# Two-layer RGCN with residual layer norm in raw Bass: sorted-edge segmented scan, gather and scatter-add, and a dense node path interleaved on five engines

A Trainium2 kernel in raw Bass, reviewed for correctness before it was run.

## The reference

~~~python
import numpy as np
import jax
import jax.numpy as jnp
def _softmax(x, axis=-1):
    return jax.nn.softmax(x, axis=axis)
def _gelu(x):
    return jax.nn.gelu(x, approximate=True)
def _silu(x):
    return jax.nn.silu(x)
def _sigmoid(x):
    return jax.nn.sigmoid(x)
def _layernorm(x, axis=-1, eps=1e-05):
    m = jnp.mean(x, axis=axis, keepdims=True)
    v = jnp.var(x, axis=axis, keepdims=True)
    return (x - m) / jnp.sqrt(v + eps)
def _scatter_add(tgt, idx, src, axis=0):
    return tgt.at[idx].add(src)
def _segment_sum(src, seg, n):
    return jax.ops.segment_sum(src, seg, n)
kernel_name = 'mk_gnn_resnorm_d1_gnn_r32_7e2069'
def setup_inputs(seed: int=0):
    np.random.seed(seed)
    _w = jnp.asarray
    def _rec_inputs():
        import jax
        import jax.numpy as jnp
        _gk = jax.random.key(seed)
        x = -1.785e-05 + 0.08841 * jax.random.normal(jax.random.fold_in(_gk, 1), (50000, 128), jnp.float32)
        src = jax.random.randint(jax.random.fold_in(_gk, 2), (25000,), 0, 50000, jnp.int32)
        dst = jnp.minimum((50000 * jax.random.uniform(jax.random.fold_in(_gk, 3), (25000,)) ** 2.0).astype(jnp.int32), 49999)
        _o = jnp.argsort(dst, stable=True)
        src = src[_o]
        dst = dst[_o]
        edge_type_16 = jax.random.randint(jax.random.fold_in(_gk, 12), (25000,), 0, 16, jnp.int32)
        return (x, src, dst, edge_type_16)
    x, src, dst, edge_type_16 = _rec_inputs()
    def _L0_gnn_setup():
        import jax, jax.numpy as jnp
        import numpy as np
        N_ENT = 50000
        N_REL = 16
        N_BASES = 8
        H_DIM = 128
        N_EDGES = 25000
        def _rgcn_layer(h, src, dst, rel, basis, w_comp, loop_w, bias):
            W = jnp.einsum('rb,bio->rio', w_comp, basis)
            seg = dst.astype(jnp.int32) * N_REL + rel.astype(jnp.int32)
            agg = jax.ops.segment_sum(h[src], seg, num_segments=N_ENT * N_REL)
            agg = agg.reshape(N_ENT, N_REL, -1)
            msg = jnp.einsum('nri,rio->no', agg, W)
            out = msg + h @ loop_w + bias
            return jax.nn.relu(out)
        key = jax.random.key(seed)
        ks = jax.random.split(key, 12)
        s = 1.0 / np.sqrt(H_DIM)
        inp = {'entity_emb': jax.random.normal(ks[0], (N_ENT, H_DIM), jnp.float32) * s, 'basis1': jax.random.normal(ks[1], (N_BASES, H_DIM, H_DIM), jnp.float32) * s, 'w_comp1': jax.random.normal(ks[2], (N_REL, N_BASES), jnp.float32) * (1.0 / np.sqrt(N_BASES)), 'loop_w1': jax.random.normal(ks[3], (H_DIM, H_DIM), jnp.float32) * s, 'bias1': jnp.zeros((H_DIM,), jnp.float32), 'basis2': jax.random.normal(ks[4], (N_BASES, H_DIM, H_DIM), jnp.float32) * s, 'w_comp2': jax.random.normal(ks[5], (N_REL, N_BASES), jnp.float32) * (1.0 / np.sqrt(N_BASES)), 'loop_w2': jax.random.normal(ks[6], (H_DIM, H_DIM), jnp.float32) * s, 'bias2': jnp.zeros((H_DIM,), jnp.float32), 'src': jax.random.randint(ks[7], (N_EDGES,), 0, N_ENT, jnp.int32), 'dst': jax.random.randint(ks[8], (N_EDGES,), 0, N_ENT, jnp.int32), 'rel_type': jax.random.randint(ks[9], (N_EDGES,), 0, N_REL, jnp.int32)}
        return inp
    _L0_gnn_all = _L0_gnn_setup()
    _L0_gnn_in = {k: v for k, v in _L0_gnn_all.items() if k in ('basis1', 'w_comp1', 'loop_w1', 'bias1', 'basis2', 'w_comp2', 'loop_w2', 'bias2')}
    del _L0_gnn_all
    return {'x': x, 'src': src, 'dst': dst, 'edge_type_16': edge_type_16, 'L0_gnn_basis1': _L0_gnn_in['basis1'], 'L0_gnn_w_comp1': _L0_gnn_in['w_comp1'], 'L0_gnn_loop_w1': _L0_gnn_in['loop_w1'], 'L0_gnn_bias1': _L0_gnn_in['bias1'], 'L0_gnn_basis2': _L0_gnn_in['basis2'], 'L0_gnn_w_comp2': _L0_gnn_in['w_comp2'], 'L0_gnn_loop_w2': _L0_gnn_in['loop_w2'], 'L0_gnn_bias2': _L0_gnn_in['bias2']}
def reference(x, src, dst, edge_type_16, L0_gnn_basis1, L0_gnn_w_comp1, L0_gnn_loop_w1, L0_gnn_bias1, L0_gnn_basis2, L0_gnn_w_comp2, L0_gnn_loop_w2, L0_gnn_bias2):
    import jax
    import jax.numpy as jnp
    def _L0_gnn_ref(entity_emb, basis1, w_comp1, loop_w1, bias1, basis2, w_comp2, loop_w2, bias2, src, dst, rel_type):
        import jax, jax.numpy as jnp
        import numpy as np
        N_ENT = 50000
        N_REL = 16
        N_BASES = 8
        H_DIM = 128
        N_EDGES = 25000
        def _rgcn_layer(h, src, dst, rel, basis, w_comp, loop_w, bias):
            W = jnp.einsum('rb,bio->rio', w_comp, basis)
            seg = dst.astype(jnp.int32) * N_REL + rel.astype(jnp.int32)
            agg = jax.ops.segment_sum(h[src], seg, num_segments=N_ENT * N_REL)
            agg = agg.reshape(N_ENT, N_REL, -1)
            msg = jnp.einsum('nri,rio->no', agg, W)
            out = msg + h @ loop_w + bias
            return jax.nn.relu(out)
        h = _rgcn_layer(entity_emb, src, dst, rel_type, basis1, w_comp1, loop_w1, bias1)
        h = _rgcn_layer(h, src, dst, rel_type, basis2, w_comp2, loop_w2, bias2)
        return h
    x = _layernorm(x + _L0_gnn_ref(x, L0_gnn_basis1, L0_gnn_w_comp1, L0_gnn_loop_w1, L0_gnn_bias1, L0_gnn_basis2, L0_gnn_w_comp2, L0_gnn_loop_w2, L0_gnn_bias2, src, dst, edge_type_16), axis=-1)
    return x
_drawn_inputs = setup_inputs
def setup_inputs(seed=0):
    import zlib
    import numpy as np
    out = dict(_drawn_inputs(seed))
    spreads = {'L0_gnn_bias1': (0.0, 0.1), 'L0_gnn_bias2': (0.0, 0.1)}
    factors = {}
    for name, (base, spread) in spreads.items():
        noise = np.random.default_rng([zlib.crc32(name.encode()), seed]).standard_normal(out[name].shape)
        drawn = base * np.exp(spread * noise) if base else spread * noise
        out[name] = jnp.asarray(drawn.astype(out[name].dtype))
    for name, factor in factors.items():
        out[name] = (out[name] * factor).astype(out[name].dtype)
    return out
~~~

## The kernel

A first version; none has passed the check yet.

The kernel computes both relational layers by gathering source rows in 196 chunks of 128 edges, multiplying each chunk by the eight bases, and mixing the products with per-edge coefficients. Because the edges are sorted by `dst`, a segmented scan sums each run, and only the last edge of a run is scatter-added into its node row; every other lane goes to a private dummy row. The dense product `h @ loop_w` for 48 blocks of 1024 nodes plus a tail is interleaved with the edge pipeline and stored before the scatters begin. A final triple-buffered pass applies the ReLU, the residual and the layer norm.

~~~python
from contextlib import ExitStack
import concourse.bass as bass
from concourse import mybir
F32 = mybir.dt.float32
BF16 = mybir.dt.bfloat16
I32 = mybir.dt.int32
ALU = mybir.AluOpType
ACT = mybir.ActivationFunctionType
AX = mybir.AxisListType
P = 128
N = 50000
E = 25000
D = 128
NREL = 16
NB = 8
CH = -(-E // P)
U = 4
TURNS = CH // U
FULL = E // P
REST = E - FULL * P
HALF1 = FULL - P
J = 8
Q = 4
BLK = J * P
NBLK = N // BLK
TAILQ = (N - NBLK * BLK) // P
TAIL = N - NBLK * BLK - TAILQ * P
NBUF = 2
DTURNS = NBLK // U
HALVES = 2 * NBLK + 2
SC = 14
DUMMY = 2 * N
ROWS = DUMMY + SC * P
FJ = 10
FBLK = FJ * P
FN = N // FBLK
FBUF = 3
EPS = 1e-5
def build_rgcn(nc, x, src, dst, rel, basis1, w_comp1, loop_w1, bias1,
               basis2, w_comp2, loop_w2, bias2, out):
    ctx = ExitStack()
    with ctx:
        def sb(name, shape, dt=F32):
            return ctx.enter_context(nc.sbuf_tensor(name, shape, dt))
        def ps(name, shape):
            return ctx.enter_context(nc.psum_tensor(name, shape, F32))
        def sem(name):
            return ctx.enter_context(nc.semaphore(name))
        nodes = nc.dram_tensor("nodes", (ROWS, D), F32).ap()
        same_d = nc.dram_tensor("same_d", (CH * P,), BF16).ap()
        sums = sb("sums", [P, CH, D])
        same = sb("same", [P, CH * P], BF16)
        coef = [sb(f"coef{l}", [P, CH, NB]) for l in range(2)]
        src_i = sb("src_i", [P, CH], I32)
        put_i = [sb(f"put_i{l}", [P, CH], I32) for l in range(2)]
        dst_f = sb("dst_f", [P, CH])
        last_f = sb("last_f", [P, CH])
        rel_f = sb("rel_f", [P, CH])
        basis = [sb(f"basis{l}", [P, NB, D]) for l in range(2)]
        loop_w = [sb(f"loop_w{l}", [P, D]) for l in range(2)]
        ident = sb("ident", [P, P])
        bias1_c = sb("bias1_c", [P, 1])
        bias2_b = sb("bias2_b", [P, D])
        w_b = [sb(f"w_b{l}", [P, NREL * NB]) for l in range(2)]
        rel_no = sb("rel_no", [P, NREL])
        unsorted_i = sb("unsorted_i", [1, 1], I32)
        xin = sb("xin", [P, NBUF, J, D])
        yout = sb("yout", [P, NBUF, J, D])
        stage = sb("stage", [P, 2, D])
        gT = sb("gT", [P, 2, P])
        msg = sb("msg", [P, 2, D])
        run = sb("run", [P, 2, P])
        xT = sb("xT", [P, 2, Q * P])
        def scratch(first, chunks):
            return sums[:, first:first + chunks, :]
        raw = {k: scratch(CH - 20 + 2 * i, 2).bitcast(I32) for i, k in enumerate(("src", "dst", "nxt", "prv", "rel"))}
        val = {k: scratch(CH - 10 + 2 * i, 2) for i, k in enumerate(("src", "dst", "last", "rel"))}
        bigger = scratch(CH - 2, 2)
        dummy_i = sums[:, CH - 22:CH - 20, :].rearrange("p a d -> p (a d)")[:, 0:CH].bitcast(I32)
        away = sums[:, CH - 24:CH - 22, :].rearrange("p a d -> p (a d)")[:, 0:CH]
        same_h = sums[:, CH - 25, :].bitcast(BF16).rearrange("p (a d) -> p a d", a=2)
        zeros = scratch(CH - 39, SC)
        eq = [scratch(CH - 45, 4).rearrange("p (s a) d -> p s (a d)", s=2)[:, :, 0:CH],
              yout[:, :, :, :].rearrange("p s j d -> p s (j d)")[:, :, 0:CH]]
        rel_no_i = sums[:, CH - 46, 32:32 + NREL].bitcast(I32)
        ones_c = sums[:, CH - 46, 64:65]
        worst = sums[:, CH - 46, 65:66]
        ps_g = ps("ps_g", [P, 4, P])
        ps_m = ps("ps_m", [P, 4, P])
        ps_x = ps("ps_x", [P, Q * P])
        ps_y = ps("ps_y", [P, Q * D])
        ps_b = [ps(f"ps_b{s}", [P, NB, D]) for s in range(2)]
        cleared = sem("cleared")
        idx_in = sem("idx_in")
        weights_in = sem("weights_in")
        ident_ok = sem("ident_ok")
        iota_ok = sem("iota_ok")
        vdone = sem("vdone")
        setup_t = sem("setup_t")
        idx_ok = sem("idx_ok")
        coef_ok = sem("coef_ok")
        same_w = sem("same_w")
        same_in = sem("same_in")
        zero_w = sem("zero_w")
        gathered = [sem(f"gathered{u}") for u in range(U)]
        staged = sem("staged")
        gt_made = sem("gt_made")
        gt_moved = sem("gt_moved")
        based = sem("based")
        msg_made = sem("msg_made")
        msg_t = sem("msg_t")
        scanned = sem("scanned")
        run_t = sem("run_t")
        summed = sem("summed")
        linked = sem("linked")
        halved = sem("halved")
        x_in = [sem(f"x_in{b}") for b in range(NBUF)]
        xt_made = sem("xt_made")
        xt_moved = sem("xt_moved")
        y_made = sem("y_made")
        y_moved = sem("y_moved")
        y_out = [sem(f"y_out{b}") for b in range(NBUF)]
        put = [sem(f"put{u}") for u in range(SC)]
        f_in = [sem(f"f_in{b}") for b in range(FBUF)]
        f_sum = sem("f_sum")
        f_stat = sem("f_stat")
        f_var = sem("f_var")
        f_std = sem("f_std")
        f_norm = sem("f_norm")
        f_done = sem("f_done")
        f_out = [sem(f"f_out{b}") for b in range(FBUF)]
        def y_total(b, l):
            return 16 * (NBLK // NBUF + 2 * (b == 0)) * (l + 1)
        def put_total(u, l):
            return 16 * (l + 1) * (CH // SC)
        def node_block(k, l):
            t = x if l == 0 else nodes
            return t[bass.ds(k * BLK, BLK), :].rearrange("(p j) d -> p j d", j=J)
        def wait(eng, s, v):
            if not isinstance(v, int) or v > 0:
                eng.wait_ge(s, v)
        def final_tiles(b):
            h = sums[:, 20 * b:20 * b + FJ, :]
            xx = sums[:, 20 * b + FJ:20 * b + 2 * FJ, :]
            return h, xx
        def last_load(sp):
            def load(k, b):
                h, xx = final_tiles(b)
                sp.dma_start(h, nodes[bass.ds(k * FBLK + N, FBLK), :].rearrange("(p j) d -> p j d", j=FJ)).then_inc(f_in[b], 16)
                sp.dma_start(xx, x[bass.ds(k * FBLK, FBLK), :].rearrange("(p j) d -> p j d", j=FJ)).then_inc(f_in[b], 16)
            def store(k, b):
                h, xx = final_tiles(b)
                sp.wait_ge(f_done, k + 1)
                sp.dma_start(out[bass.ds(k * FBLK, FBLK), :].rearrange("(p j) d -> p j d", j=FJ), xx).then_inc(f_out[b], 16)
            for b in range(FBUF):
                load(b, b)
            with sp.Fori(0, FN // FBUF - 1) as r:
                for b in range(FBUF):
                    store(r * FBUF + b, b)
                    sp.wait_ge(f_out[b], r * 16 + 16)
                    load(r * FBUF + (b + FBUF), b)
            for b in range(FBUF):
                store(FN - FBUF + b, b)
            h, xx = final_tiles(0)
            sp.wait_ge(f_out[0], 16 * (FN // FBUF))
            sp.dma_start(h[0:TAIL, 0, :], nodes[2 * N - TAIL:2 * N, :]).then_inc(f_in[0], 16)
            sp.dma_start(xx[0:TAIL, 0, :], x[N - TAIL:N, :]).then_inc(f_in[0], 16)
            sp.wait_ge(f_done, FN + 1)
            sp.dma_start(out[N - TAIL:N, :], xx[0:TAIL, 0, :]).then_inc(f_out[0], 16)
            for b in range(FBUF):
                sp.wait_ge(f_out[b], 16 * (FN // FBUF + (b == 0)))
        def stage_stats(dve):
            small = sums[:, 100, :]
            return {
                "bn": [sums[:, 102 + b, 0:6 * FJ].rearrange("p (j s) -> p j s", s=6) for b in range(FBUF)],
                "s": [sums[:, 106 + b, 0:FJ] for b in range(FBUF)],
                "d": [sums[:, 106 + b, 16:16 + FJ] for b in range(FBUF)],
                "q": [sums[:, 106 + b, 32:32 + FJ] for b in range(FBUF)],
                "v": [sums[:, 106 + b, 48:48 + FJ] for b in range(FBUF)],
                "r": [sums[:, 106 + b, 64:64 + FJ] for b in range(FBUF)],
                "o": [sums[:, 106 + b, 80:80 + FJ] for b in range(FBUF)],
            }
        def last_vector(dve, f):
            def add_rows(k, b, rows, nj, turn):
                h, xx = final_tiles(b)
                dve.wait_ge(f_in[b], turn * 32 + 32)
                hv, xv = (a[0:rows, 0:nj, :].rearrange("p j d -> p (j d)") for a in (h, xx))
                nc.vector.scalar_tensor_tensor(out=hv, in0=hv, scalar=0.0, in1=xv,
                                               op0=ALU.max, op1=ALU.add).then_inc(f_sum, 1)
                dve.wait_ge(f_sum, k + 1)
                for j in range(nj):
                    i = nc.vector.bn_stats(f["bn"][b][0:rows, j, :], h[0:rows, j, :])
                i.then_inc(f_stat, 1)
            def var(k, b, rows, nj):
                g = {n: f[n][b][0:rows, 0:nj] for n in "sdqvro"}
                bn = f["bn"][b][0:rows, 0:nj, :]
                dve.wait_ge(f_stat, k + 1)
                nc.vector.tensor_tensor(g["s"], bn[:, :, 1], bn[:, :, 4], ALU.add)
                nc.vector.tensor_tensor(g["d"], bn[:, :, 1], bn[:, :, 4], ALU.subtract)
                nc.vector.tensor_tensor(g["q"], bn[:, :, 2], bn[:, :, 5], ALU.add).then_inc(f_var, 1)
                dve.wait_ge(f_var, k * 4 + 1)
                nc.vector.tensor_tensor(g["d"], g["d"], g["d"], ALU.mult)
                nc.vector.tensor_scalar(g["q"], g["q"], 1.0 / D, EPS, ALU.mult, ALU.add).then_inc(f_var, 1)
                dve.wait_ge(f_var, k * 4 + 2)
                nc.vector.scalar_tensor_tensor(out=g["v"], in0=g["d"], scalar=0.25, in1=g["q"],
                                               op0=ALU.mult, op1=ALU.add).then_inc(f_var, 1)
            def scale(k, b, rows, nj):
                g = {n: f[n][b][0:rows, 0:nj] for n in "sdqvro"}
                dve.wait_ge(f_std, k + 1)
                nc.vector.reciprocal(g["r"], g["q"]).then_inc(f_var, 1)
                dve.wait_ge(f_var, k * 4 + 4)
                nc.vector.scalar_tensor_tensor(out=g["o"], in0=g["s"], scalar=-0.5, in1=g["r"],
                                               op0=ALU.mult, op1=ALU.mult).then_inc(f_norm, 1)
            def one(k, b, turn, rows=P, nj=FJ):
                add_rows(k, b, rows, nj, turn)
                var(k, b, rows, nj)
                scale(k, b, rows, nj)
            with dve.Fori(0, FN // FBUF) as r:
                for b in range(FBUF):
                    one(r * FBUF + b, b, r)
            one(FN, 0, FN // FBUF, TAIL, 1)
        block = ctx.enter_context(nc.Block())
        @block.sync
        def _(sp):
            def load_edges(tile, a, shift):
                cut = P * P + shift
                if shift < 0:
                    sp.dma_start(tile[0:1, 0, 1:P], a[0:P - 1].rearrange("(p j) -> p j", p=1)).then_inc(idx_in, 16)
                    sp.dma_start(tile[1:P, 0, :], a[P - 1:cut].rearrange("(p j) -> p j", j=P)).then_inc(idx_in, 16)
                else:
                    sp.dma_start(tile[:, 0, :], a[shift:cut].rearrange("(p j) -> p j", j=P)).then_inc(idx_in, 16)
                end = cut + HALF1 * P
                left = min(REST, E - end)
                sp.dma_start(tile[0:HALF1, 1, :], a[cut:end].rearrange("(p j) -> p j", j=P)).then_inc(idx_in, 16)
                sp.dma_start(tile[HALF1:HALF1 + 1, 1, 0:left],
                             a[end:end + left].rearrange("(p j) -> p j", p=1)).then_inc(idx_in, 16)
            sp.wait_ge(cleared, 1)
            load_edges(raw["src"], src, 0)
            load_edges(raw["dst"], dst, 0)
            load_edges(raw["nxt"], dst, 1)
            load_edges(raw["prv"], dst, -1)
            load_edges(raw["rel"], rel, 0)
            sp.dma_start(w_b[0][:, :], w_comp1.rearrange("r b -> (r b)").partition_broadcast(P)).then_inc(weights_in, 16)
            sp.dma_start(w_b[1][:, :], w_comp2.rearrange("r b -> (r b)").partition_broadcast(P)).then_inc(weights_in, 16)
            sp.dma_start(basis[0][:, :, :], basis1.rearrange("b i o -> i b o")).then_inc(weights_in, 16)
            sp.dma_start(basis[1][:, :, :], basis2.rearrange("b i o -> i b o")).then_inc(weights_in, 16)
            sp.dma_start(loop_w[0][:, :], loop_w1).then_inc(weights_in, 16)
            sp.dma_start(loop_w[1][:, :], loop_w2).then_inc(weights_in, 16)
            sp.dma_start(bias1_c[:, :], bias1.rearrange("(p a) -> p a", a=1)).then_inc(weights_in, 16)
            sp.dma_start(bias2_b[:, :], bias2.partition_broadcast(P)).then_inc(weights_in, 16)
            sp.dma_start(nodes[DUMMY:ROWS, :].rearrange("(s p) d -> p s d", p=P), zeros[:, :, :]).then_inc(zero_w, 16)
            sp.wait_ge(same_w, 1)
            sp.dma_start(same_d[0:P * P].rearrange("(p j) -> p j", j=P), same_h[:, 0, :]).then_inc(same_w, 16)
            sp.dma_start(same_d[P * P:CH * P].rearrange("(p j) -> p j", j=P), same_h[0:CH - P, 1, :]).then_inc(same_w, 16)
            sp.wait_ge(same_w, 33)
            sp.dma_start(same[:, :], same_d.partition_broadcast(P)).then_inc(same_in, 16)
            for l in range(2):
                if l == 1:
                    for u in range(SC):
                        sp.wait_ge(put[u], put_total(u, 0))
                for b in range(NBUF):
                    sp.dma_start(xin[:, b, :, :], node_block(b, l)).then_inc(x_in[b], 16)
                h0 = l * HALVES
                def move_block(k, b, more):
                    if more:
                        sp.wait_ge(xt_made, k * 2 + (h0 + 2))
                        sp.dma_start(xin[:, b, :, :], node_block(k + NBUF, l)).then_inc(x_in[b], 16)
                    sp.wait_ge(y_moved, k * 2 + (h0 + 2))
                    sp.dma_start(nodes[bass.ds(k * BLK + l * N, BLK), :].rearrange("(p j) d -> p j d", j=J),
                                 yout[:, b, :, :]).then_inc(y_out[b], 16)
                with sp.Fori(0, NBLK // NBUF - 1) as r:
                    for b in range(NBUF):
                        move_block(r * NBUF + b, b, True)
                t = x if l == 0 else nodes
                lo = NBLK * BLK
                mid = lo + TAILQ * P
                sp.wait_ge(xt_made, h0 + 2 * (NBLK - 1))
                sp.dma_start(xin[:, 0, 0:TAILQ, :], t[lo:mid, :].rearrange("(p j) d -> p j d", j=TAILQ)).then_inc(x_in[0], 16)
                sp.dma_start(xin[0:TAIL, 0, TAILQ, :], t[mid:N, :]).then_inc(x_in[0], 16)
                for b in range(NBUF):
                    move_block(NBLK - NBUF + b, b, False)
                sp.wait_ge(y_moved, h0 + HALVES)
                sp.dma_start(nodes[l * N + lo:l * N + mid, :].rearrange("(p j) d -> p j d", j=TAILQ),
                             yout[:, 0, 0:TAILQ, :]).then_inc(y_out[0], 16)
                sp.dma_start(nodes[l * N + mid:l * N + N, :], yout[0:TAIL, 0, TAILQ, :]).then_inc(y_out[0], 16)
            for u in range(SC):
                sp.wait_ge(put[u], put_total(u, 1))
            last_load(sp)
        @block.gpsimd
        def _(pool):
            limit = pool.snap(pool.to_reg(ROWS - 1))
            pool.memset(ident[:, :], 0.0).then_inc(ident_ok, 1)
            pool.wait_ge(ident_ok, 1)
            pool.affine_select(out=ident[:, :], in_=ident[:, :], compare_op=ALU.not_equal, fill=1.0,
                               base=0, pattern=[[-1, P]], channel_multiplier=1).then_inc(ident_ok, 1)
            pool.iota(dummy_i, pattern=[[0, CH // SC], [P, SC]], base=DUMMY, channel_multiplier=1).then_inc(iota_ok, 1)
            pool.iota(rel_no_i, pattern=[[1, NREL]], base=0, channel_multiplier=0).then_inc(iota_ok, 1)
            pool.wait_ge(idx_ok, 1)
            flag = pool.value_load(unsorted_i[0:1, 0:1], min_val=0, max_val=E)
            def scatter(l, c):
                pool.wait_ge(summed, l * CH + c + 1)
                if l * CH + c >= SC:
                    pool.wait_ge(put[c % SC], 16 * (l * (CH // SC) + c // SC))
                pool.indirect_dma_start(
                    out=nodes[:, :], out_offset=bass.IndirectOffsetOnAxis(ap=put_i[l][:, c:c + 1], axis=0),
                    in_=sums[:, c, :], in_offset=None, bounds_check=limit, oob_is_err=True,
                    compute_op=ALU.add).then_inc(put[c % SC], 16)
            for l in range(2):
                table = x if l == 0 else nodes
                for c in range(CH):
                    if l == 0 and c == CH - 46:
                        pool.wait_ge(coef_ok, 1)
                        pool.wait_ge(zero_w, 16)
                        pool.wait_ge(same_w, 33)
                        pool.wait_ge(setup_t, 1)
                    if l * CH + c >= U:
                        turn = l * TURNS + c // U
                        pool.wait_ge(gathered[c % U], 16 * turn)
                    pool.indirect_dma_start(
                        out=sums[:, c, :], out_offset=None, in_=table[:, :],
                        in_offset=bass.IndirectOffsetOnAxis(ap=src_i[:, c:c + 1], axis=0)).then_inc(gathered[c % U], 16)
                for b in range(NBUF):
                    pool.wait_ge(y_out[b], y_total(b, l))
                for c in range(CH):
                    scatter(l, c)
                for u in range(SC):
                    pool.wait_ge(put[u], put_total(u, l))
        @block.vector
        def _(dve):
            steps = [0]
            def step(ins):
                steps[0] += 1
                ins.then_inc(vdone, 1)
                dve.wait_ge(vdone, steps[0])
            step(nc.vector.memset(raw["src"], 0))
            step(nc.vector.memset(raw["dst"], DUMMY))
            step(nc.vector.memset(raw["nxt"], DUMMY))
            step(nc.vector.memset(raw["prv"], -1))
            step(nc.vector.memset(zeros, 0.0))
            step(nc.vector.memset(ones_c, 1.0))
            nc.vector.memset(raw["rel"], 0).then_inc(cleared, 1)
            dve.wait_ge(idx_in, 16 * 16)
            step(nc.vector.tensor_copy(val["src"], raw["src"]))
            step(nc.vector.tensor_copy(val["dst"], raw["dst"]))
            step(nc.vector.tensor_copy(val["rel"], raw["rel"]))
            step(nc.vector.tensor_tensor(val["last"], raw["dst"], raw["nxt"], ALU.not_equal))
            nc.vector.tensor_tensor(same_h, raw["dst"], raw["prv"], ALU.is_equal).then_inc(same_w, 1)
            step(nc.vector.tensor_tensor(bigger, raw["dst"], raw["nxt"], ALU.is_gt))
            step(nc.vector.reduce_sum(worst, bigger.rearrange("p a d -> p (a d)"), axis=AX.X))
            dve.wait_ge(setup_t, 1)
            step(nc.vector.tensor_copy(src_i[:, :], ps_b[0][:, 0:4, :].rearrange("p a d -> p (a d)")[:, 0:CH]))
            step(nc.vector.tensor_copy(dst_f[:, :], ps_b[0][:, 4:8, :].rearrange("p a d -> p (a d)")[:, 0:CH]))
            step(nc.vector.tensor_copy(last_f[:, :], ps_b[1][:, 0:4, :].rearrange("p a d -> p (a d)")[:, 0:CH]))
            step(nc.vector.tensor_copy(rel_f[:, :], ps_b[1][:, 4:8, :].rearrange("p a d -> p (a d)")[:, 0:CH]))
            step(nc.vector.tensor_copy(unsorted_i[:, :], ps_m[0:1, 0, 0:1]))
            dve.wait_ge(iota_ok, 2)
            step(nc.vector.tensor_tensor(away, dst_f[:, :], dummy_i, ALU.subtract))
            step(nc.vector.tensor_tensor(away, away, last_f[:, :], ALU.mult))
            step(nc.vector.tensor_tensor(put_i[0][:, :], away, dummy_i, ALU.add))
            step(nc.vector.scalar_tensor_tensor(out=put_i[1][:, :], in0=last_f[:, :], scalar=float(N),
                                                in1=put_i[0][:, :], op0=ALU.mult, op1=ALU.add))
            step(nc.vector.tensor_copy(rel_no[:, :], rel_no_i))
            nc.vector.memset(coef[0][:, :, :], 0.0).then_inc(idx_ok, 1)
            dve.wait_ge(weights_in, 16 * 8)
            def coefficients(l):
                for r in range(NREL):
                    step(nc.vector.tensor_scalar(eq[l][:, r % 2, :], rel_f[:, :], rel_no[:, r:r + 1], None, ALU.is_equal))
                    for b in range(NB):
                        i = nc.vector.scalar_tensor_tensor(out=coef[l][:, :, b], in0=eq[l][:, r % 2, :],
                                                           scalar=w_b[l][:, r * NB + b:r * NB + b + 1],
                                                           in1=coef[l][:, :, b], op0=ALU.mult, op1=ALU.add)
                    if r < NREL - 1:
                        step(i)
                    else:
                        i.then_inc(coef_ok, 1)
            dve.wait_ge(idx_ok, 1)
            coefficients(0)
            dve.wait_ge(coef_ok, 1)
            dve.wait_ge(same_in, 16)
            def messages(c, s, l, n, links, half):
                wait(dve, based, n * 2 + (1 + half))
                if half == 0:
                    wait(dve, msg_t, n - 1)
                for b in range(half * NB // 2, (half + 1) * NB // 2):
                    cf = coef[l][:, bass.ds(c, 1), b:b + 1].rearrange("p a b -> p (a b)")
                    if b == 0:
                        i = nc.vector.tensor_scalar(msg[:, s, :], ps_b[s][:, b, :], cf, None, ALU.mult)
                    else:
                        dve.wait_ge(linked, links + b)
                        i = nc.vector.scalar_tensor_tensor(out=msg[:, s, :], in0=ps_b[s][:, b, :], scalar=cf,
                                                           in1=msg[:, s, :], op0=ALU.mult, op1=ALU.add)
                    if b == NB // 2 - 1:
                        i.then_inc(halved, 1)
                        dve.wait_ge(halved, n + 1)
                    elif b < NB - 1:
                        i.then_inc(linked, 1)
                    else:
                        i.then_inc(msg_made, 1)
            def scan(c, s, n, first):
                wait(dve, msg_t, n + 1)
                wait(dve, run_t, n - 1)
                if not first:
                    wait(dve, scanned, n)
                nc.vector.tensor_tensor_scan(run[:, s, :], same[:, bass.ds(c * P, P)], ps_m[:, 0, :],
                                             0.0 if first else run[:, 1 - s, P - 1:P],
                                             ALU.mult, ALU.add).then_inc(scanned, 1)
            def move_y(l, h, b, j, nj=Q, tail=0):
                wait(dve, y_made, h + 1)
                def move(rows, j, nj, q):
                    o = yout[0:rows, b, j:j + nj, :]
                    y = ps_y[0:rows, q * D:(q + nj) * D].rearrange("p (j d) -> p j d", d=D)
                    if l == 0:
                        return nc.vector.tensor_copy(o, y)
                    return nc.vector.tensor_tensor(o, y, bias2_b[0:rows, :].unsqueeze(1).to_broadcast([rows, nj, D]), ALU.add)
                i = move(P, j, nj, 0)
                if tail:
                    i = move(tail, j + nj, 1, nj)
                i.then_inc(y_moved, 1)
            for l in range(2):
                L = l * CH
                H = l * HALVES
                def step_m(it, u, m_, c_, dense, l=l, L=L, H=H):
                    n = it * U + (L + u - 1)
                    links = it * (U * 6) + (L + u - 1) * 6
                    if m_:
                        messages(it * U + (u - 1), (u + 1) % 2, l, n, links, 0)
                    if dense == 2 or (dense and not (isinstance(it, int) and it == 0 and u == 0)):
                        pb = (u + 1) % 2
                        move_y(l, it * (2 * U) + (H + 2 * u - 1), pb, Q)
                    if m_:
                        messages(it * U + (u - 1), (u + 1) % 2, l, n, links - 1, 1)
                    if c_:
                        scan(it * U + (u - 2), u % 2, it * U + (L + u - 2), isinstance(it, int) and it * U + u - 2 == 0)
                    if dense == 1:
                        b = u % 2
                        wait(dve, y_out[b], it * (16 * U // 2) + (16 * (u // 2) + (y_total(b, 0) if l else 0)))
                        move_y(l, it * (2 * U) + (H + 2 * u), b, 0)
                for u in range(U):
                    step_m(0, u, u >= 1, u >= 2, 1)
                with dve.Fori(1, DTURNS) as it:
                    for u in range(U):
                        step_m(it, u, True, True, 1)
                move_y(l, H + 2 * NBLK - 1, 1, Q)
                dve.wait_ge(y_out[0], y_total(0, l) - 32)
                move_y(l, H + 2 * NBLK, 0, 0)
                move_y(l, H + 2 * NBLK + 1, 0, Q, TAILQ - Q, TAIL)
                with dve.Fori(DTURNS, TURNS) as it:
                    for u in range(U):
                        step_m(it, u, True, True, 0)
                step_m(TURNS, 0, True, True, 0)
                step_m(TURNS, 1, False, True, 0)
                if l == 0:
                    step(nc.vector.memset(coef[1][:, :, :], 0.0))
                    for b in range(NBUF):
                        dve.wait_ge(y_out[b], y_total(b, 0))
                    coefficients(1)
                    dve.wait_ge(coef_ok, 2)
            fstat = stage_stats(dve)
            last_vector(dve, fstat)
        @block.scalar
        def _(act):
            act.wait_ge(weights_in, 16 * 8)
            def stage_rows(c, u, n, turn16):
                wait(act, gathered[u % U], turn16)
                wait(act, gt_made, n - 1)
                nc.scalar.copy(stage[:, u % 2, :],
                               sums[:, bass.ds(c, 1), :].rearrange("p a d -> p (a d)")).then_inc(staged, 1)
            def move_t(l, o, i):
                if l == 0:
                    return nc.scalar.copy(o, i)
                return nc.scalar.activation(o, i, ACT.Relu, bias=bias1_c[:, 0:1])
            def move_run(c, n):
                wait(act, run_t, n + 1)
                nc.scalar.copy(sums[:, bass.ds(c, 1), :].rearrange("p a d -> p (a d)"), ps_g[:, 1, :]).then_inc(summed, 1)
            def move_x(l, h, s, cols=Q * P):
                wait(act, xt_made, h + 1)
                wait(act, y_made, h - 1)
                move_t(l, xT[:, s, 0:cols], ps_x[:, 0:cols]).then_inc(xt_moved, 1)
            for l in range(2):
                L = l * CH
                H = l * HALVES
                def step_m(it, u, next_, a_, d_, dense, l=l, L=L, H=H):
                    if next_:
                        v = (u + 1) % U
                        it_ = it if u + 1 < U else it + 1
                        stage_rows(it * U + (u + 1), v, it * U + (L + u + 1), it_ * 16 + (16 + 16 * l * TURNS))
                    if d_:
                        if a_:
                            wait(act, gt_made, it * U + (L + u + 1))
                        move_run(it * U + (u - 4), it * U + (L + u - 4))
                    if a_:
                        n = it * U + (L + u)
                        wait(act, gt_made, n + 1)
                        wait(act, based, n * 2 - 2)
                        move_t(l, gT[:, u % 2, :], ps_g[:, 0, :]).then_inc(gt_moved, 1)
                    if dense:
                        for q in range(2):
                            move_x(l, it * (2 * U) + (H + 2 * u + q), q)
                stage_rows(0, 0, L, 16 + 16 * l * TURNS)
                for u in range(U):
                    step_m(0, u, True, True, False, True)
                with act.Fori(1, DTURNS) as it:
                    for u in range(U):
                        step_m(it, u, True, True, True, True)
                move_x(l, H + 2 * NBLK, 0)
                move_x(l, H + 2 * NBLK + 1, 1, (TAILQ - Q) * P + TAIL)
                with act.Fori(DTURNS, TURNS - 1) as it:
                    for u in range(U):
                        step_m(it, u, True, True, True, False)
                for u in range(U):
                    step_m(TURNS - 1, u, u < U - 1, True, True, False)
                for u in range(4):
                    step_m(TURNS, u, False, False, True, False)
            f = stage_stats(None)
            def one(k, b, rows=P, nj=FJ):
                h, xx = final_tiles(b)
                act.wait_ge(f_var, k * 4 + 3)
                nc.scalar.activation(f["q"][b][0:rows, 0:nj], f["v"][b][0:rows, 0:nj], ACT.Sqrt).then_inc(f_std, 1)
                act.wait_ge(f_norm, k + 1)
                for j in range(nj):
                    i = nc.scalar.activation(xx[0:rows, j, :], h[0:rows, j, :], ACT.Identity,
                                             bias=f["o"][b][0:rows, j:j + 1], scale=f["r"][b][0:rows, j:j + 1])
                i.then_inc(f_done, 1)
            with act.Fori(0, FN // FBUF) as r:
                for b in range(FBUF):
                    one(r * FBUF + b, b)
            one(FN, 0, TAIL, 1)
        @block.tensor
        def _(pe):
            pe.wait_ge(ident_ok, 2)
            pe.wait_ge(vdone, 12)
            pe.wait_ge(vdone, 12)
            homes = {"src": (0, 0), "dst": (0, 4), "last": (1, 0), "rel": (1, 4)}
            for k, (s, a) in homes.items():
                o = ps_b[s][:, a:a + 4, :].rearrange("p a d -> p (a d)")
                nc.tensor.transpose(o[:, 0:P], val[k][:, 0, :], ident[:, :])
                nc.tensor.transpose(o[:, P:CH], val[k][0:CH - P, 1, :], ident[0:CH - P, 0:CH - P])
            nc.tensor.matmul(ps_m[0:1, 0, 0:1], ones_c, worst, start=True, stop=True).then_inc(setup_t, 1)
            pe.wait_ge(weights_in, 16 * 8)
            pe.wait_ge(idx_ok, 1)
            for l in range(2):
                L = l * CH
                H = l * HALVES
                bl = basis[l][:, :, :].rearrange("p b d -> p (b d)")
                def node_t(h, s, b, j, tiles=Q, tail=0, x_count=None, l=l):
                    if x_count is not None:
                        pe.wait_ge(x_in[b], x_count)
                    wait(pe, xt_moved, h)
                    for q in range(tiles):
                        i = nc.tensor.transpose(ps_x[:, q * P:(q + 1) * P], xin[:, b, j + q, :], ident[:, :])
                    if tail:
                        i = nc.tensor.transpose(ps_x[:, tiles * P:tiles * P + tail], xin[0:tail, b, j + tiles, :],
                                                ident[0:tail, 0:tail])
                    i.then_inc(xt_made, 1)
                def node_mm(h, s, tiles=Q, tail=0, l=l):
                    wait(pe, xt_moved, h + 1)
                    wait(pe, y_moved, h)
                    for q in range(tiles):
                        i = nc.tensor.matmul(ps_y[:, q * D:(q + 1) * D], xT[:, s, q * P:(q + 1) * P],
                                             loop_w[l][:, :], start=True, stop=True)
                    if tail:
                        i = nc.tensor.matmul(ps_y[0:tail, tiles * D:(tiles + 1) * D],
                                             xT[:, s, tiles * P:tiles * P + tail],
                                             loop_w[l][:, :], start=True, stop=True)
                    i.then_inc(y_made, 1)
                def times_bases(n, s, half, bl=bl):
                    o = ps_b[s][:, :, :].rearrange("p b d -> p (b d)")
                    w = NB // 2 * D
                    if half == 0:
                        wait(pe, msg_made, n - 1)
                    nc.tensor.matmul(o[:, half * w:(half + 1) * w], gT[:, s, :], bl[:, half * w:(half + 1) * w],
                                     start=True, stop=True).then_inc(based, 1)
                def step_m(it, u, a_, b_, c_, d_, dense, l=l, L=L, H=H):
                    m = it * U + (L + u)
                    wait(pe, gt_moved, m if a_ or b_ else L + CH)
                    wait(pe, summed, m - 4 if d_ else (L if l else 0))
                    if d_:
                        wait(pe, scanned, m - 3)
                    if a_:
                        wait(pe, staged, m + 1)
                        if d_:
                            nc.tensor.transpose(ps_g[:, 1, :], run[:, u % 2, :], ident[:, :]).then_inc(run_t, 1)
                        nc.tensor.transpose(ps_g[:, 0, :], stage[:, u % 2, :], ident[:, :]).then_inc(gt_made, 1)
                    elif d_:
                        nc.tensor.transpose(ps_g[:, 1, :], run[:, u % 2, :], ident[:, :]).then_inc(run_t, 1)
                    if b_:
                        times_bases(m - 1, (u + 1) % 2, 0)
                    if c_:
                        wait(pe, msg_made, m - 1)
                        wait(pe, scanned, m - 2)
                        nc.tensor.transpose(ps_m[:, 0, :], msg[:, u % 2, :], ident[:, :]).then_inc(msg_t, 1)
                    h = it * (2 * U) + (H + 2 * u)
                    if dense:
                        node_t(h, 0, u % 2, 0, x_count=it * (16 * U // 2)
                               + (16 * (u // 2 + 1) + (y_total(u % 2, 0) if l else 0)))
                        if not (isinstance(it, int) and it == 0 and u == 0):
                            node_mm(h - 1, 1)
                    if b_:
                        times_bases(m - 1, (u + 1) % 2, 1)
                    if dense:
                        node_t(h + 1, 1, u % 2, Q)
                        node_mm(h, 0)
                for u in range(U):
                    step_m(0, u, True, u >= 1, u >= 2, False, True)
                with pe.Fori(1, DTURNS) as it:
                    for u in range(U):
                        step_m(it, u, True, True, True, True, True)
                h = H + 2 * NBLK
                node_t(h, 0, 0, 0, x_count=y_total(0, l))
                node_mm(h - 1, 1)
                node_t(h + 1, 1, 0, Q, TAILQ - Q, TAIL)
                node_mm(h, 0)
                node_mm(h + 1, 1, TAILQ - Q, TAIL)
                with pe.Fori(DTURNS, TURNS) as it:
                    for u in range(U):
                        step_m(it, u, True, True, True, True, False)
                step_m(TURNS, 0, False, True, True, True, False)
                step_m(TURNS, 1, False, False, True, True, False)
                step_m(TURNS, 2, False, False, False, True, False)
                step_m(TURNS, 3, False, False, False, True, False)
_INS = ['x', 'src', 'dst', 'edge_type_16', 'L0_gnn_basis1', 'L0_gnn_w_comp1', 'L0_gnn_loop_w1', 'L0_gnn_bias1',
        'L0_gnn_basis2', 'L0_gnn_w_comp2', 'L0_gnn_loop_w2', 'L0_gnn_bias2']
def kernel(**inputs):
    import numpy as _np
    import concourse.bacc as _bacc
    from concourse import mybir as _mybir
    from concourse.bass_utils import run_bass_kernel_spmd as _run
    nc = _bacc.Bacc("TRN2", target_bir_lowering=False, num_devices=1)
    arrays, args = {}, []
    for name in _INS:
        a = _np.ascontiguousarray(inputs[name])
        arrays[f"in_{name}"] = a
        args.append(nc.dram_tensor(f"in_{name}", a.shape, _mybir.dt.from_np(a.dtype), kind="ExternalInput").ap())
    args.append(nc.dram_tensor("out_rows", (N, D), _mybir.dt.float32, kind="ExternalOutput").ap())
    build_rgcn(nc, *args)
    r = _run(nc, [arrays], core_ids=[0])
    return r.results[0]["out_rows"]
~~~

## The check

The check is the build for the chip, then a run in the instruction-level simulator with its race detector on. The run must end, and the outputs must be finite and agree with the reference within bounds. The ways it can end:

A. it passes
B. a data race: two accesses to the same memory (SBUF, PSUM or DRAM) that nothing orders, a PSUM bank conflict among them
C. a semaphore race: a wait that different increments can meet, or an increment or clear that is not ordered with a wait and can change what the wait sees
D. deadlock or hang: instructions wait on each other for ever, whether the build finds the cycle, the simulator stops, or the run times out
E. NaN or inf turns up in an output or on the way
F. wrong values: finite, but they differ from the reference by more than the check allows
G. a read of memory that was never written or still holds another tile's data, or an access out of bounds
H. the build refuses the kernel: no space, an operand or instruction that the hardware rules do not allow, or a check of the builder such as low-precision accumulation
I. the chip stops the program with an error

## The review, before the run

**Space.** The SBUF tensors total about 203.7 KB per partition, against about 208 KiB usable. PSUM uses exactly eight banks: `ps_g`, `ps_m`, `ps_x` and `ps_y` take one each, and the two `ps_b` take two each. Each bases matmul writes 512 columns, which is one bank.

**Setup.**
- `load_edges` issues 3+3+3+4+3 = 16 DMAs, which matches `wait_ge(idx_in, 16 * 16)`.
- The pieces end at 24960, 24961 and 24959, with 40, 39 and 40 elements left. The padding comes from the memsets.
- The twelfth `step` is `worst`, so `vdone` 12 covers every DVE-written operand of the PE setup.
- `same_w` mixes one DVE increment with two DMAs. The wait for 1 comes before either DMA is issued, and 33 is the full total.
- Scratch begins at chunk 150. The gather of that chunk waits for `coef_ok`, `zero_w`, `same_w` and `setup_t`, which covers every scratch user.

**Edge pipeline at step m.** PE handles gather m, bases m-1, message m-2 and run m-4.
- `ps_g` holds two results in one bank. PE writes only after `gt_moved >= m` and `summed >= m-4`. ACT reads the run only after `gt_made >= m+1`, so no PE write overlaps an ACT read.
- `ps_b[s]`: half 0 waits `msg_made >= n-1`. DVE reads half 0 while PE fills half 1, which is the other bank.
- `ps_m`: the transpose waits `scanned >= m-2`.
- `gT` is guarded by `based >= 2n-2`, `stage` by `gt_made >= n-1`, `msg` by `msg_t >= n-1`, and `run` by `run_t >= n-1`.
- `linked` rises by 6 per chunk. Half 1 is called with `links - 1`, so b=5 waits for links+4, which b=4 supplies. The b=3 to b=4 dependency is carried by `halved`.

**Dense path.**
- `x_in` and `y_out` receive 26 and 24 DMAs per layer for buffers 0 and 1, as `y_total` says.
- Block k = 4it+u needs 32it+16(u//2+1), which is what `x_count` gives.
- The tail is 6 tiles of 128 plus 80 rows, with transposes, moves and stores in agreement.
- DVE waits `y_total - 32`, the store of block 46, before it reuses `yout[0]`. SP issues that store without needing the tail moves, so there is no cycle.
- Walking PE, ACT, DVE and SP through steps 0, 4, 47, the tail, 195 to 199 and the layer change finds no circular wait.

**Scatter.** Each destination has exactly one last edge. Dummy rows differ by lane and by `c % 14`, and a reused slot waits for its `put`. Pool waits for all `y_out` before the first add, and SP waits for all `put` before it reads `nodes`. Dummy rows are zeroed first.

**Final pass.** `f_var` gains 4 per block, and its waits are 4k+1 to 4k+4. The `bn_stats` halves combine as M2/128 + 0.25·d², which is right for two groups of 64. `f_in` is waited at both DMAs' total. Tile reuse follows `f_out`.

**Numerics.** All floating-point data is fp32 except the 0/1 mask. Indices stay below 2^24. Layer 1's bias and ReLU are applied on the transposed side, where features lie on partitions.

**Least trust.** In layer 2 the gathers name `table[:, :]`, all of `nodes`, while SP stores to rows N to 2N with nothing ordering the two. Up to 14 scatter-adds into `nodes[:, :]` are also in flight together. The rows actually touched are disjoint: gathers use rows below N, and the dummy rows are separate. This is a race only if the detector judges whole access patterns rather than rows.

Second is the builder. `coef[l][:, bass.ds(c, 1), b:b + 1].rearrange("p a b -> p (a b)")` merges unit dims of unequal stride and serves as a register-addressed scalar. The `iota` also writes a flat 196-wide view with a 14×14 pattern.

A 56%, B 17%, C 3%, D 4%, E 1%, F 4%, G 2%, H 12%, I 1%

Forecast: A

## The result

The version passed the check.

## Why

The pass shows that the build accepted the kernel, the run ended, the detector stayed silent and the outputs agreed. No earlier try and no run with a part left out is shown. The reasons below are read from the code, and every slip named is not run.

**One bank for two transposes.** `ps_g` is one PSUM bank. In step m, PE writes the run into slot 1 and then the gather into slot 0, after `gt_moved` m and `summed` m-4. ACT could read slot 1 as soon as `run_t` rises, while PE still writes slot 0. The line `wait(act, gt_made, it * U + (L + u + 1))` before `move_run` closes that gap. Without it, PE and ACT could meet in the bank.

**Bases.** Each half of `ps_b[s]` is 512 fp32 columns, one bank. DVE reads half 0 after `based` 2n+1 while PE fills half 1 in the other bank. PE reuses the slot only after `wait(pe, msg_made, n - 1)`, when chunk n-2 has been fully read.

**The `linked` count.** Per chunk, b = 0, 1, 2 and b = 4, 5, 6 increment it, which makes six. At b=4 three have arrived, and the call passes `links - 1`, so the wait is for links+3. With plain `links`, b=4 would wait for links+4, which only b=4 itself supplies, and DVE would hang.

**Node buffers.** Before DVE writes block 4it+u into `yout`, it waits for 32it + 16(u//2), plus `y_total(b, 0)` in layer 2, exactly the earlier stores from that buffer. At the tail it waits `y_total(0, l) - 32`. The full total would include the two tail stores, and SP issues those only after DVE's tail moves.

**Scratch inside `sums`.** The lowest scratch chunk is 150. Pool's gather of chunk `CH - 46` first waits for `coef_ok`, `zero_w`, `same_w` and `setup_t`, which cover the DVE, SP and PE users.

**Scatter-adds.** `dst` is sorted, so each node with edges has one last edge and its row is named once per layer. Every other lane goes to row `DUMMY` + 128(c mod 14) + p. The wait on `put[c % SC]` keeps two adds of one slot from overlapping, so the 14 adds in flight touch different rows. A single set of dummy rows would have had adds in flight on the same bytes. Pool waits for all `y_out` before the first add, so no dense store lands on top of a sum.

**Padding.** Lanes past edge 24999 hold `dst` = `nxt` = `DUMMY`, so `last` is 0 and they go to dummy rows. The final real edge sees `nxt` = `DUMMY`, so it counts as last.

**Final pass.** `f_var` rises by 4 per block against waits 4k+1 to 4k+4. A tile is reloaded only after its `f_out`, which follows ACT's `f_done`. Both remainders are 50000 mod 128 = 80 rows, so one `TAIL` serves the dense tail and the last block.

**Not settled.** In layer 2 the gathers name all of `nodes` while SP stores rows N to 2N. The rows are disjoint and nothing was reported. Whether the detector resolves rows from the index values, or leaves such DMAs out, is not shown. The error margin is not shown either. `flag` is loaded from `unsorted_i` and never used, so unsorted `dst` has no other path; that case is not run.

## On a chip

The Trainium skill's PSUM page says two engines on one bank and quadrant at once raise a hardware error instead of stalling, so the `gt_made` wait before `move_run` must hold under real timing too; the code orders it, but no chip run is shown. The skill's ScalarE activation page gives `Sqrt` a loose error budget, so the layer norm's accuracy on a chip remains to be measured.

## The review in hindsight

The forecast was right. What decided it was putting numbers on each shared slot: the `ps_g` order through `gt_made`, the six `linked` increments against `links - 1`, and the 26 and 24 DMAs behind `y_total`.

The review named the layer-2 access to `nodes` as least trusted and gave B 17%. It argued that the rows are disjoint and that the risk lay in how the detector judges them. The pass agrees with that but does not show how the detector works. The two builder doubts, the merged `coef` slice and the 14×14 `iota` pattern, were accepted by the build.

There are two real flaws. "Each destination has exactly one last edge" was stated without its condition. It holds only because `setup_inputs` sorts by `dst`, and the unused `flag` shows that the kernel does not act when the order is wrong.

"Walking PE, ACT, DVE and SP … finds no circular wait" named steps but no wait values, and left out Pool. Pool's waits on `coef_ok` and `y_out` belong in that walk. They are safe, because DVE's first coefficients depend on no gather or scatter, and the dense stores depend on no scatter of the same layer.

## What to carry to other kernels

When two results of one engine share a PSUM bank, check that no write into the bank can overlap a read of either result: the reader must be ordered against the other slot's writes and not only after its own, and the next write must be ordered after the read; the Trainium skill's PSUM page says to guard by bank and quadrant. Where a counter skips some links of a chain, count the increments available at each wait and make sure that no wait needs the increment of its own instruction. For scatter-adds in flight together, work out the rows named within one DMA and across all DMAs in flight, padding lanes included, and write down which property of the input keeps them distinct.
